# A change to a kernel

A Trainium2 kernel in raw Bass. Each change is traced through the code before it is run; then its result is given, and at the end why.

## The inputs

From the reference program:

~~~python
kernel_name = 'mk_adj_ffn_d1_adj_r2_a80c9a'
~~~

The reference program's inputs, by name, type and shape:

~~~text
x: float32 [128, 128, 128]
adj: int32 [128, 128, 128]
L0_gnn_a0: float32 [128, 1]
L0_gnn_a1: float32 [128, 1]
L0_gnn_a2: float32 [128, 1]
L0_gnn_a3: float32 [128, 1]
L0_gnn_bias: float32 [128]
L0_ffn_gate_w: float32 [128, 16]
L0_ffn_gate_b: float32 [16]
L0_ffn_w1: float32 [16, 128, 256]
L0_ffn_w2: float32 [16, 128, 256]
L0_ffn_w3: float32 [16, 256, 128]
~~~

## The kernel

This version passes the check below. Parts that the changes do not touch are left out, as marked.

~~~python
from contextlib import ExitStack
import concourse.bass as bass
from concourse import mybir
G, P, D = 128, 128, 128
E, HID = 16, 256
KINDS = 4
GB = 4
GROUPS = G // GB
EPS = 1e-5
NEG = -1.0e30
TOKENS = G * P
CAP = TOKENS + P
FULL_TILES = 2 * TOKENS // P
TILES = FULL_TILES + E - 1
DUMMY = E * CAP
XS_ROWS = DUMMY + E * P
# ... lines 17 to 23 stand in the diff
LAST = TILES - (TPG * (GROUPS - 1) - (E - 1))
LIST = TILES + LAST
DEPTH = 4
ALU = mybir.AluOpType
# ... lines 28 to 31 left out
U32 = mybir.dt.uint32
I32 = mybir.dt.int32
X = mybir.AxisListType.X
def build(nc, x, adj, a0, a1, a2, a3, bias, gate_w, gate_b, w1, w2, w3, out):
    xs = nc.dram_tensor("dispatched", [XS_ROWS, ROW], F32, kind="Internal").ap()
    y = nc.dram_tensor("expert_rows", [Y_ROWS, D], F32, kind="Internal").ap()
    with ExitStack() as ctx:
        def sb(name, shape, dt=F32):
            return ctx.enter_context(nc.sbuf_tensor(name, shape, dt))
        def ps(name):
            return ctx.enter_context(nc.psum_tensor(name, [P, 512], F32))
        def sem(name):
            return ctx.enter_context(nc.semaphore(name))
        xall = sb("xall", [P, G * D])
        w12 = sb("w12", [P, E * 2 * HID])
        w3s = sb("w3s", [P, E * 2 * D])
        adji = [sb(f"adji{b}", [P, GB * P], I32) for b in range(2)]
        adjb = sb("adjb", [P, GB * P], BF16)
        st = sb("st", [P, 2 * GB, 6])
        mv = sb("mv", [P, 2 * GB, 2])
# ... lines 52 to 58 stand in the diff
        mask = sb("mask", [P, KINDS, GB * P], U16)
        sel = sb("sel", [P, GB * P])
        lk = sb("lk", [P, GB * P])
        al = sb("al", [P, GB * P])
        hx = [sb(f"hx{b}", [P, 2 * GB * ROW]) for b in range(2)]
        h2T = sb("h2T", [P, GB * P])
        lg = sb("lg", [P, GB, E])
        lg2 = sb("lg2", [P, GB, E])
        eq = sb("eq", [P, GB, E])
        wq = sb("wq", [P, GB, E])
        oh1 = sb("oh1", [P, GB, E])
        oh2 = sb("oh2", [P, GB, E])
        m1 = sb("m1", [P, GB])
        m2 = sb("m2", [P, GB])
        mx = sb("mx", [P, GB])
        dlt = sb("dlt", [P, GB])
        th = sb("th", [P, GB])
        dsp = sb("dsp", [P, GB * E], BF16)
        pos = sb("pos", [P, GB, E])
        pm = sb("pm", [P, 2, GB, E])
        slotf = sb("slotf", [P, 2, GB])
        slot = [sb(f"slot{b}", [P, 2 * GB], U32) for b in range(2)]
        run = sb("run", [P, E])
# ... lines 82 to 87 left out
        padx = sb("padx", [P, E, ROW])
        padi = sb("padi", [P, E], I32)
        padi2 = sb("padi2", [P, E], I32)
        pslot = sb("pslot", [P, E], U32)
        basef = sb("basef", [1, E])
        cnti = sb("cnti", [1, E], I32)
        cnth = sb("cnth", [1, E], I32)
        full = sb("full", [1, E])
        done = sb("done", [1, E])
        new = sb("new", [1, E])
        pre = [sb(f"pre{i}", [1, 2 * E]) for i in range(2)]
        sx = sb("sx", [1, E])
        reg = sb("reg", [1, E + 1])
        dreg = sb("dreg", [1, E])
        cmp = sb("cmp", [1, LAST, E])
        pr = sb("pr", [1, LAST, E])
        ek = sb("ek", [1, LAST])
        rr = sb("rr", [1, LAST])
        cidx = sb("cidx", [1, LAST])
        cidx128 = sb("cidx128", [1, LAST])
        listE = sb("listE", [1, LIST], I32)
        listR = sb("listR", [1, LIST], I32)
        tailf = sb("tailf", [1, 1])
        taili = sb("taili", [1, 1], I32)
        ident = sb("ident", [P, P])
        identb = sb("identb", [P, P], BF16)
        tri = sb("tri", [P, P], BF16)
# ... lines 115 to 120 stand in the diff
        iop = sb("iop", [P, 1])
        bE = ctx.enter_context(nc.psum_tensor("bE", [P, 2, 512], F32))
        bT, bR, bH0, bH1, bXH, bO = [ps(n) for n in ("bT", "bR", "bH0", "bH1", "bXH", "bO")]
        bH = [bH0, bH1]
        adjTp = bR[:, 0:GB * P // 2].bitcast(BF16)
        s_x = [sem(f"x_landed{b}") for b in range(2)]
        s_adj = [sem(f"adj_landed{b}") for b in range(2)]
        s_w = sem("weights_landed")
        s_small = sem("small_landed")
        s_c = sem("pool_constants")
        s_cv = sem("dve_constants")
        s_pad0 = sem("pads_built")
        s_dummy = sem("dummy_tiles_stored")
        s_ln = sem("norm_steps")
        s_h = sem("h_written")
        s_adjb = sem("adj_cast")
        s_th = sem("h_transposed")
        s_sc = sem("h_scaled")
        s_adjT = sem("adjT_copied")
        s_mask = sem("masks")
        s_clr = sem("sel_cleared")
        s_e = sem("e_ready")
        s_sel = sem("e_selected")
        s_lk = sem("leaky")
# ... lines 145 to 151 stand in the diff
        s_h2T = sem("h2T_copied")
        s_lg = sem("logits")
        s_rt = sem("route_steps")
        s_gt = sem("gate_tanh")
        s_gate = sem("gates_written")
        s_pf = sem("prefix")
        s_so = sem("slot_steps")
        s_li = sem("list_steps")
        s_list = sem("list_appended")
        s_disp = [sem(f"dispatched{b}") for b in range(2)]
        s_padi = sem("pad_slots")
# ... lines 163 to 178 left out
        def wait(eng, s, count):
            if not isinstance(count, int) or count > 0:
                eng.wait_ge(s, count)
        def apart(eng):
# ... lines 183 to 207 stand in the diff
            with eng.Fori(LOOP[0], LOOP[1]) as s:
                walk(fn, s, LOOP[0], LOOP[1] - 1)
            for s in range(LOOP[1], LAST_S + 1):
                walk(fn, s, s, s)
        def has(s, c):
            return not isinstance(s, int) or 0 <= 2 * TPG * s + c < TILES
        def tile(s, c):
            return s * (2 * TPG) + c
# ... lines 216 to 221 stand in the diff
            x_g = x.rearrange("g p d -> p g d")
            adj_g = adj.rearrange("g i j -> i g j")
            def load_group(u, s, b):
                if isinstance(u, int) and u >= GROUPS:
                    return
                sp.dma_start(xall[:, bass.ds(u * (GB * D), GB * D)].rearrange("p (g d) -> p g d", g=GB),
                             x_g[:, bass.ds(u * GB, GB), :]).then_inc(s_x[b], 16)
# ... lines 229 to 245 left out
            sp.dma_start(xs[DUMMY:DUMMY + E * P, :].rearrange("(e p) r -> p e r", p=P), padx[:, :, :]).then_inc(s_dummy, 16)
            sp.wait_ge(s_dummy, 16)
            def body(step, s, b, c):
                u = s * 2 + b
                if step == "T1" and not (isinstance(s, int) and u + 2 >= GROUPS):
                    wait(sp, s_adjb, u + 1)
                    apart(sp)
# ... lines 253 to 263 stand in the diff
                    sp.dma_start(xg[c % RING][:, :], xs[bass.ds(row, P), :]).then_inc(s_xg[c % RING], 16)
            program(sp, body)
            yin = [w12[:, r * 1024:(r + 1) * 1024] for r in range(4)]
            y_g = y[0:2 * TOKENS, :].rearrange("(g p c) d -> p g (c d)", p=P, c=2)
            for r in range(YRING):
                last = max(t for t in range(TILES) if t % YRING == r)
                sp.wait_ge(s_y[r], 16 * (last // YRING + 1))
# ... lines 271 to 273 left out
            with sp.Fori(1, GROUPS // 4) as t:
                for r in range(4):
                    sp.wait_ge(s_a2, t * 4 + (r - 3))
                    sp.dma_start(yin[r].rearrange("p (g d) -> p g d", g=GB),
                                 y_g[:, bass.ds(t * (4 * GB) + r * GB, GB), :]).then_inc(s_yin[r], 16)
        @block.gpsimd
        def _(pool):
            nc.gpsimd.memset(ident[:, :], 0.0).then_inc(s_c, 1)
            nc.gpsimd.memset(identb[:, :], 0.0).then_inc(s_c, 1)
# ... lines 283 to 288 stand in the diff
                           allow_small_or_imprecise_dtypes=True).then_inc(s_c, 1)
            nc.gpsimd.iota(run[:, :], pattern=[[CAP, E]], base=0, channel_multiplier=0,
                           allow_small_or_imprecise_dtypes=True).then_inc(s_c, 1)
            nc.gpsimd.iota(basef[:, :], pattern=[[CAP, E]], base=0, channel_multiplier=0,
                           allow_small_or_imprecise_dtypes=True).then_inc(s_c, 1)
            nc.gpsimd.iota(cidx[:, :], pattern=[[1, LAST]], base=0, channel_multiplier=0,
                           allow_small_or_imprecise_dtypes=True).then_inc(s_c, 1)
            nc.gpsimd.iota(cidx128[:, :], pattern=[[P, LAST]], base=0, channel_multiplier=0,
                           allow_small_or_imprecise_dtypes=True).then_inc(s_c, 1)
            nc.gpsimd.iota(tok[:, :].rearrange("p (u c g) -> p u c g", c=2, g=GB),
# ... lines 299 to 332 stand in the diff
                            out=xs[:, :], out_offset=bass.IndirectOffsetOnAxis(ap=pslot[:, e:e + 1], axis=0),
                            in_=padx[:, e, :], in_offset=None).then_inc(s_pads, 16)
                if step == "F" and has(s, c - DEPTH):
                    o = c - DEPTH
                    wait(pool, s_yo, tile(s, o) + 1)
                    apart(pool)
                    nc.gpsimd.indirect_dma_start(
                        out=y[:, :],
                        out_offset=bass.IndirectOffsetOnAxis(ap=xg[o % RING][:, D:D + 1].bitcast(U32), axis=0),
                        in_=yo[o % YRING][:, :], in_offset=None).then_inc(s_y[o % YRING], 16)
# ... lines 343 to 357 stand in the diff
                    for g in range(GB):
                        last = nc.tensor.transpose(adjTp[:, g * P:(g + 1) * P], adjb[:, g * P:(g + 1) * P], identb[:, :])
                    last.then_inc(s_th, 1)
                if step in ("E01", "E23"):
                    wait(pe, s_sc, u + 1)
                    pair = 0 if step == "E01" else 1
                    wait(pe, s_sel, (u * 2 + pair) * KINDS)
                    for g in (2 * pair, 2 * pair + 1):
# ... lines 366 to 378 stand in the diff
                if step == "LOG":
                    wait(pe, s_h2T, u + 1)
                    wait(pe, s_adjT, (u + 2) if not (isinstance(s, int) and u + 1 >= GROUPS) else GROUPS)
                    for g in range(GB):
                        last = nc.tensor.matmul(bR[:, g * E:(g + 1) * E], h2T[:, g * P:(g + 1) * P], gw[:, :], start=True, stop=True)
                    last.then_inc(s_lg, 1)
                if step == "PREF":
# ... lines 386 to 391 left out
                    for g in range(GB):
                        last = nc.tensor.matmul(bR[:, 2 * n:2 * n + E], ones[:, :], dsp[:, g * E:(g + 1) * E],
                                                start=False, stop=(g == GB - 1), skip_group_check=True)
                    last.then_inc(s_pf, 1)
                if step == "F":
                    slot_f(s, b, c)
            def slot_f(s, b, c):
                u = s * 2 + b
                x_, h_, t_, o_ = c, c - 1, c - 3, c - DEPTH
# ... lines 401 to 408 stand in the diff
                        wait(pe, s_xg[x_ % RING], 16 * lap(s, x_, RING))
                        last = nc.tensor.transpose(bXH[:, 0:P], xg[x_ % RING][:, 0:D], ident[:, :])
                    if has(s, t_):
                        wait(pe, s_hid, tile(s, t_) + 1)
                        for h in range(2):
                            last = nc.tensor.transpose(bXH[:, (1 + h) * P:(2 + h) * P], hid[t_ % 2][:, h * P:(h + 1) * P], ident[:, :])
                    last.then_inc(s_tp, 1)
# ... lines 416 to 421 left out
                if has(s, o_):
# ... lines 423 to 425 left out
                    for h in range(2):
                        last = nc.tensor.matmul(bO[:, 0:D], xh[(c - 1) % 2][:, (1 + h) * P:(2 + h) * P],
                                                w3s[:, bass.ds(e * (2 * D) + h * D, D)], start=(h == 0), stop=(h == 1))
                    last.then_inc(s_o, 1)
            program(pe, body)
# ... lines 431 to 449 stand in the diff
                if step == "TANH":
# ... lines 451 to 457 stand in the diff
                if step == "F":
                    x_, h_, t_, o_ = c, c - 1, c - 3, c - DEPTH
                    if has(s, x_) or has(s, t_):
                        lo = 0 if has(s, x_) else P
                        hi = 3 * P if has(s, t_) else P
                        wait(act, s_tp, tile(s, c) + 1)
                        wait(act, s_hp, tile(s, c) - 1 if has(s, c - 2) else 0)
                        wait(act, s_o, tile(s, c) - 4)
                        nc.scalar.activation(xh[c % 2][:, lo:hi], bXH[:, lo:hi], ACT.Copy).then_inc(s_xh, 1)
                    if has(s, h_):
                        wait(act, s_hp, tile(s, h_) + 1)
                        wait(act, s_hid, tile(s, h_) - 1)
                        nc.scalar.activation(sl[h_ % 2][:, :], bH[h_ % 2][:, 0:HID], ACT.Silu).then_inc(s_sl, 1)
                    if has(s, o_):
                        wait(act, s_o, tile(s, o_) + 1)
# ... lines 473 to 478 stand in the diff
            with act.Fori(0, GROUPS // 4) as t:
                for r in range(4):
                    act.wait_ge(s_a2, t * 4 + (r + 1))
                    act.dma_start(out_g[:, bass.ds(t * (4 * GB) + r * GB, GB), :],
                                  yout[r].rearrange("p (g d) -> p g d", g=GB)).then_inc(s_out[r], 16)
            for r in range(4):
                act.wait_ge(s_out[r], 16 * (GROUPS // 4))
# ... lines 486 to 493 stand in the diff
            v.memset(pre[1][:, :], 0.0)
            v.memset(tailf[:, :], 0.0)
# ... lines 496 to 660 stand in the diff
                    dve.wait_ge(s_so, at + 1)
                    v.tensor_tensor(pm[:, 0, :, :], pos[:, :, :], oh1[:, :, :], ALU.mult).then_inc(s_so, 1)
                    v.tensor_tensor(pm[:, 1, :, :], pos[:, :, :], oh2[:, :, :], ALU.mult).then_inc(s_so, 1)
# ... lines 664 to 683 stand in the diff
                        wait(dve, s_sl, tile(s, h_) + 1)
# ... lines 685 to 692 stand in the diff
            def combine(t, r):
                dve.wait_ge(s_yin[r], t * 16 + 16)
                wait(dve, s_out[r], t * 16)
                xv = xall[:, bass.ds(t * (4 * GB * D) + r * GB * D, GB * D)].rearrange("p (g d) -> p g d", g=GB)
                v.tensor_tensor(yout[r], yin[r][:, :, 0, :], yin[r][:, :, 1, :], ALU.add).then_inc(s_a1, 1)
                dve.wait_ge(s_a1, t * 4 + (r + 1))
                v.tensor_tensor(yout[r], yout[r], xv, ALU.add).then_inc(s_a2, 1)
# ... lines 700 to 707 left out
def kernel(**inputs):
# ... lines 709 to 714 left out
    for name in _INS:
        a = _np.ascontiguousarray(inputs[name])
        arrays[f"in_{name}"] = a
        args.append(nc.dram_tensor(f"in_{name}", a.shape, _mybir.dt.from_np(a.dtype), kind="ExternalInput").ap())
# ... lines 719 to 722 left out
~~~

## The check

Each version is built for the chip and then run in the instruction-level simulator with its race detector on. The run must end, and the outputs must be finite and agree with the reference within bounds. A version can fail by a data race, a semaphore race, a deadlock, NaN or inf, wrong values, a read of memory that it has not written, or a refusal by the build. The simulator fills memory that was never written with NaN and refuses most reads of bytes that still belong to an earlier tile.

## Change 1, to the kernel above

~~~diff
--- before.py
+++ after.py
@@ -17,7 +17,7 @@
 Y_ROWS = 2 * TOKENS + 2 * E * P
 ROW = D + 2
 TPG = FULL_TILES // GROUPS
-LAG = 4
+LAG = 5
 RING = 16
 YRING = 8
 NEW = TPG + E - 1
@@ -52,7 +52,8 @@
         ve = sb("ve", [P, 2 * GB])
         rs = sb("rs", [P, 2 * GB])
         nt = sb("nt", [P, 2 * GB])
-        hN = sb("hN", [P, GB * D])
+        nmr = sb("nmr", [P, 2 * GB])
+        hN = [sb(f"hN{b}", [P, GB * D]) for b in range(2)]
         hT = sb("hT", [P, GB * P])
         sc = sb("sc", [P, GB, KINDS, P])
         adjT = sb("adjT", [P, GB * P], BF16)
@@ -115,6 +116,9 @@
         ones = sb("ones", [P, P], BF16)
         acol = sb("acol", [P, KINDS])
         biasr = sb("biasr", [P, D])
+        bres = sb("bres", [P, D])
+        bpart = sb("bpart", [P, D], BF16)
+        bias3 = sb("bias3", [P, GB * D], BF16)
         gw = sb("gw", [P, E])
         gbr = sb("gbr", [P, E])
         wt = sb("wt", [P, E])
@@ -145,7 +149,8 @@
         s_tanh = sem("tanh")
         s_al = sem("alpha")
         s_go = sem("gnn_out")
-        s_xb = sem("x_plus_bias")
+        s_bias = sem("bias_split_steps")
+        s_hx = sem("second_rows_copied")
         s_x1 = sem("x1_written")
         s_h2 = sem("h2_written")
         s_t2 = sem("h2_transposed")
@@ -183,25 +188,25 @@
             eng.sem_inc(s_apart, 1)
         def bc(ap, shape):
             return ap.to_broadcast(shape)
-        ORDER = ["ADJ", "F0", "T1", "LOG", "F1", "ROUTE", "MASK", "F2", "E01", "PREF", "F3", "SLOT", "E23",
-                 "F4", "D0", "TANH", "F5", "D1", "LIST", "OUT", "F6", "LN2", "F7", "T2"]
-        BEHIND = {"LOG", "ROUTE", "PREF", "SLOT", "LIST", "D0", "D1"}
+        ORDER = [("OUT", 1), ("F", 0), ("X1", 0), ("T1", 0), ("EVA", 0), ("F", 1), ("D0", 2), ("NA", 0), ("EVB", 0), ("F", 2),
+                 ("D1", 2), ("NB", 0), ("EVC", 0), ("F", 3), ("D2", 2), ("MASK", 0), ("E01", 0), ("H2", 1), ("T2", 1), ("F", 4),
+                 ("D3", 2), ("CP01", 0), ("H2T", 1), ("LOG", 1), ("HX", 1), ("H1", -1), ("E23", 0), ("F", 5), ("RA", 1),
+                 ("F", 6), ("RB", 1), ("TANH", 0), ("PREF", 1), ("F", 7), ("ADJ", -1), ("SLOT", 1)]
+        NORMS = ("X1", "NA", "NB")
         LAST_S = (TILES - 1 + DEPTH + TPG * LAG) // (2 * TPG)
         def walk(fn, s, first, last):
             for b in range(2):
-                for step in ORDER:
-                    if step[0] == "F":
-                        c = TPG * (b - LAG) + int(step[1:])
+                for step, back in ORDER:
+                    if step == "F":
+                        c = TPG * (b - LAG) + back
                         if 2 * TPG * last + c >= 0 and 2 * TPG * first + c < TILES + DEPTH:
                             fn("F", s, b, c)
                         continue
-                    lo, hi = 2 * first + b, 2 * last + b
-                    if step in BEHIND:
-                        if hi >= 1 and lo <= GROUPS:
-                            fn(step, s if b else s - 1, 1 - b, None)
-                    elif lo < GROUPS:
-                        fn(step, s, b, None)
-        LOOP = (3, GROUPS // 2 - 1)
+                    at = b - back
+                    lo, hi = 2 * first + at, 2 * last + at
+                    if hi >= 0 and lo < (GROUPS + 2 if step in NORMS else GROUPS):
+                        fn(step, s + at // 2 if at // 2 else s, at % 2, None)
+        LOOP = (4, GROUPS // 2 - 1)
         def program(eng, fn):
             for s in range(LOOP[0]):
                 walk(fn, s, s, s)
@@ -216,6 +221,8 @@
         def lap(s, c, ring):
             per = 2 * TPG // ring
             return s * per + (c // ring) + 1
+        NORM = 14
+        LI = 17
         hxv = [h[:, :].rearrange("p (c g r) -> p c g r", c=2, r=ROW) for h in hx]
         @block.sync
         def _(sp):
@@ -253,11 +260,11 @@
                     load_group(u + 2, s + 1, b)
                 if step == "F" and has(s, c):
                     if (c + TPG * LAG) % TPG == 0:
-                        if not (isinstance(s, int) and u - 1 > GROUPS):
-                            wait(sp, s_list, u - 1)
+                        if not (isinstance(s, int) and u - 2 > GROUPS):
+                            wait(sp, s_list, u - 2)
                             apart(sp)
-                            wait(sp, s_disp[b], s * (2 * GB * 16))
-                        if isinstance(s, int) and u == GROUPS + 1:
+                            wait(sp, s_disp[1 - b], (s - 1 + b) * (2 * GB * 16))
+                        if isinstance(s, int) and u == GROUPS + 2:
                             sp.wait_ge(s_pads, 16 * E)
                     row = sp.value_load(listR[0:1, bass.ds(tile(s, c), 1)], min_val=0, max_val=XS_ROWS - P)
                     wait(sp, s_y[c % YRING], 16 * lap(s, c - RING, YRING))
@@ -283,6 +290,7 @@
             nc.gpsimd.memset(tri[:, :], 1.0).then_inc(s_c, 1)
             nc.gpsimd.memset(ones[:, :], 1.0).then_inc(s_c, 1)
             nc.gpsimd.memset(padx[:, :, :], 0.0).then_inc(s_c, 1)
+            nc.gpsimd.memset(bias3[:, :], 0.0).then_inc(s_c, 1)
             nc.gpsimd.iota(wt[:, :], pattern=[[-1, E]], base=E, channel_multiplier=0,
                            allow_small_or_imprecise_dtypes=True).then_inc(s_c, 1)
             nc.gpsimd.iota(iop[:, :], pattern=[[0, 1]], base=0, channel_multiplier=1,
@@ -299,34 +307,29 @@
                            pattern=[[2 * P * GB, GROUPS], [1, 2], [2 * P, GB]], base=0, channel_multiplier=2).then_inc(s_c, 1)
             nc.gpsimd.iota(padi[:, :], pattern=[[P, E]], base=2 * TOKENS, channel_multiplier=1).then_inc(s_c, 1)
             nc.gpsimd.iota(padi2[:, :], pattern=[[P, E]], base=2 * TOKENS + E * P, channel_multiplier=1).then_inc(s_c, 1)
-            pool.wait_ge(s_c, 14)
+            pool.wait_ge(s_c, 15)
             nc.gpsimd.affine_select(out=ident[:, :], in_=ident[:, :], compare_op=ALU.not_equal, fill=1.0,
                                     base=0, pattern=[[-1, P]], channel_multiplier=1).then_inc(s_c, 1)
             nc.gpsimd.affine_select(out=identb[:, :], in_=identb[:, :], compare_op=ALU.not_equal, fill=1.0,
                                     base=0, pattern=[[-1, P]], channel_multiplier=1).then_inc(s_c, 1)
             nc.gpsimd.affine_select(out=tri[:, :], in_=tri[:, :], compare_op=ALU.is_gt, fill=0.0,
                                     base=0, pattern=[[1, P]], channel_multiplier=-1).then_inc(s_c, 1)
-            def dispatch(s, b, half):
-                u = s * 2 + b
-                if half == 0:
-                    pool.wait_ge(s_so, u * 6 + 6)
-                    pool.wait_ge(s_gate, u + 1)
-                    apart(pool)
-                for n in range(half * GB, half * GB + GB):
-                    nc.gpsimd.indirect_dma_start(
-                        out=xs[:, :], out_offset=bass.IndirectOffsetOnAxis(ap=slot[b][:, n:n + 1], axis=0),
-                        in_=hx[b][:, n * ROW:(n + 1) * ROW], in_offset=None).then_inc(s_disp[b], 16)
             def body(step, s, b, c):
                 u = s * 2 + b
-                if step == "ADJ":
+                if step == "T1":
                     wait(pool, s_lk, u)
                     apart(pool)
                     nc.gpsimd.memset(sel[:, :], NEG).then_inc(s_clr, 1)
-                if step == "D0":
-                    dispatch(s, b, 0)
-                if step == "D1":
-                    dispatch(s, b, 1)
-                if step == "LIST" and isinstance(s, int) and u == GROUPS - 1:
+                if step in ("D0", "D1", "D2", "D3"):
+                    if step == "D0":
+                        pool.wait_ge(s_hx, u + 1)
+                        pool.wait_ge(s_gate, u + 1)
+                        apart(pool)
+                    for n in range(2 * int(step[1]), 2 * int(step[1]) + 2):
+                        nc.gpsimd.indirect_dma_start(
+                            out=xs[:, :], out_offset=bass.IndirectOffsetOnAxis(ap=slot[b][:, n:n + 1], axis=0),
+                            in_=hx[b][:, n * ROW:(n + 1) * ROW], in_offset=None).then_inc(s_disp[b], 16)
+                if step == "NB" and isinstance(s, int) and u == GROUPS + 1:
                     pool.wait_ge(s_padi, 2)
                     for e in range(E):
                         nc.gpsimd.indirect_dma_start(
@@ -343,15 +346,15 @@
             program(pool, body)
         @block.tensor
         def _(pe):
-            pe.wait_ge(s_c, 17)
+            pe.wait_ge(s_c, 18)
             pe.wait_ge(s_small, 16 * 7)
             def body(step, s, b, c):
                 u = s * 2 + b
                 if step == "T1":
                     wait(pe, s_h, u + 1)
-                    wait(pe, s_h2T, u)
+                    wait(pe, s_x1, u)
                     for g in range(GB):
-                        last = nc.tensor.transpose(bT[:, g * P:(g + 1) * P], hN[:, g * D:(g + 1) * D], ident[:, :])
+                        last = nc.tensor.transpose(bT[:, g * P:(g + 1) * P], hN[b][:, g * D:(g + 1) * D], ident[:, :])
                     last.then_inc(s_th, 1)
                     wait(pe, s_adjb, u + 1)
                     wait(pe, s_so, u * 6 - 6)
@@ -366,13 +369,18 @@
                         nc.tensor.matmul(bE[:, g % 2, :], hT[:, g * P:(g + 1) * P], sc[:, g, :, :].rearrange("p k i -> p (k i)"),
                                          start=True, stop=True).then_inc(s_e, 1)
                 if step == "OUT":
+                    if isinstance(s, int) and u == 0:
+                        pe.wait_ge(s_bias, 8)
+                    wait(pe, s_h2T, u)
+                    nc.tensor.matmul(bT[:, :], ones[:, :], bias3[:, :], start=True, stop=False, skip_group_check=True)
                     wait(pe, s_al, u + 1)
                     for g in range(GB):
-                        last = nc.tensor.matmul(bT[:, g * D:(g + 1) * D], al[:, g * P:(g + 1) * P], hN[:, g * D:(g + 1) * D],
-                                                start=True, stop=True)
+                        last = nc.tensor.matmul(bT[:, g * D:(g + 1) * D], al[:, g * P:(g + 1) * P], hN[b][:, g * D:(g + 1) * D],
+                                                start=False, stop=True, skip_group_check=True)
                     last.then_inc(s_go, 1)
                 if step == "T2":
                     wait(pe, s_h2, u + 1)
+                    wait(pe, s_sc, (u + 2) if not (isinstance(s, int) and u + 1 >= GROUPS) else GROUPS)
                     for g in range(GB):
                         last = nc.tensor.transpose(bT[:, g * P:(g + 1) * P], hxv[b][:, 0, g, 0:D], ident[:, :])
                     last.then_inc(s_t2, 1)
@@ -401,8 +409,8 @@
                 if isinstance(s, int) and tile(s, c) == 0:
                     pe.wait_ge(s_w, 48)
                 if has(s, x_) or has(s, t_):
-                    if (c + TPG * LAG) % TPG == 0 and not (isinstance(s, int) and u - 1 > GROUPS):
-                        wait(pe, s_list, u - 1)
+                    if (c + TPG * LAG) % TPG == 0 and not (isinstance(s, int) and u - 2 > GROUPS):
+                        wait(pe, s_list, u - 2)
                     wait(pe, s_xh, tile(s, c))
                     last = None
                     if has(s, x_):
@@ -431,19 +439,39 @@
         @block.scalar
         def _(act):
             act.wait_ge(s_small, 16 * 7)
+            def apply(into, u, g, n):
+                return nc.scalar.activation(into, xall[:, bass.ds(u * (GB * D) + g * D, D)], ACT.Identity,
+                                            bias=nmr[:, n:n + 1], scale=rs[:, n:n + 1])
             def body(step, s, b, c):
                 u = s * 2 + b
-                if step == "T1":
-                    wait(act, s_th, u * 2 + 1)
-                    wait(act, s_e, u * GB)
-                    for k in range(KINDS):
+                if step in ("EVA", "EVB"):
+                    if step == "EVA":
+                        wait(act, s_th, u * 2 + 1)
+                        wait(act, s_e, u * GB)
+                    for k in ((0, 1) if step == "EVA" else (2, 3)):
                         nc.scalar.activation(sc[:, :, k, :], bT[:, :].rearrange("p (g i) -> p g i", g=GB), ACT.Copy,
                                              scale=acol[:, k:k + 1])
+                if step == "EVC":
                     nc.scalar.activation(hT[:, :], bT[:, :], ACT.Copy).then_inc(s_sc, 1)
                     wait(act, s_th, u * 2 + 2)
                     wait(act, s_mask, u)
                     nc.scalar.activation(adjT[:, :], adjTp[:, :], ACT.Copy).then_inc(s_adjT, 1)
-                if step == "ROUTE":
+                if step == "H2":
+                    act.wait_ge(s_ln, (u + 2) * NORM + NORM)
+                    wait(act, s_disp[b], s * (2 * GB * 16))
+                    for g in range(GB):
+                        last = apply(hxv[b][:, 0, g, 0:D], u, g, g)
+                    last.then_inc(s_h2, 1)
+                if step == "HX":
+                    wait(act, s_h2, u + 1)
+                    nc.scalar.activation(hxv[b][:, 1, :, 0:D], hxv[b][:, 0, :, 0:D], ACT.Copy).then_inc(s_hx, 1)
+                if step == "H1":
+                    wait(act, s_ln, u * NORM + NORM)
+                    wait(act, s_go, u - 1)
+                    for g in range(GB):
+                        last = apply(hN[b][:, g * D:(g + 1) * D], u, g, GB + g)
+                    last.then_inc(s_h, 1)
+                if step == "RB":
                     wait(act, s_rt, u * 14 + 14)
                     wait(act, s_gate, u)
                     nc.scalar.activation(th[:, :], dlt[:, :], ACT.Tanh, scale=0.5).then_inc(s_gt, 1)
@@ -451,7 +479,13 @@
                     wait(act, s_lk, u + 1)
                     wait(act, s_go, u)
                     nc.scalar.activation(al[:, :], lk[:, :], ACT.Tanh, scale=0.5).then_inc(s_tanh, 1)
-                if step == "T2":
+                    act.wait_ge(s_tanh, u + 1)
+                    nc.scalar.activation(al[:, :], al[:, :], ACT.Copy, bias=1.0).then_inc(s_al, 1)
+                if step == "ADJ":
+                    act.wait_ge(s_adj[b], s * 16 + 16)
+                    wait(act, s_th, u * 2)
+                    nc.scalar.activation(adjb[:, :], adji[b][:, :], ACT.Copy).then_inc(s_adjb, 1)
+                if step == "H2T":
                     wait(act, s_t2, u + 1)
                     wait(act, s_lg, u)
                     nc.scalar.activation(h2T[:, :], bT[:, :], ACT.Copy).then_inc(s_h2T, 1)
@@ -473,6 +507,8 @@
                         wait(act, s_y[o_ % YRING], 16 * (lap(s, o_, YRING) - 1))
                         nc.scalar.activation(yo[o_ % YRING][:, :], bO[:, 0:D], ACT.Copy,
                                              scale=xg[o_ % RING][:, D + 1:D + 2]).then_inc(s_yo, 1)
+            body("ADJ", 0, 0, None)
+            body("H1", 0, 0, None)
             program(act, body)
             yout = [w3s[:, r * 512:(r + 1) * 512] for r in range(4)]
             out_g = out.rearrange("g p d -> p g d")
@@ -486,8 +522,7 @@
         @block.vector
         def _(dve):
             v = nc.vector
-            LI = 17
-            dve.wait_ge(s_c, 17)
+            dve.wait_ge(s_c, 18)
             dve.wait_ge(s_small, 16 * 7)
             v.memset(done[:, :], 0.0)
             v.memset(pre[0][:, :], 0.0)
@@ -496,165 +531,232 @@
             v.memset(taili[:, :], 0).then_inc(s_cv, 1)
             v.tensor_copy(padx[:, :, D:D + 1].bitcast(U32), padi[:, :]).then_inc(s_pad0, 1)
             dve.wait_ge(s_cv, 1)
-            NORM = 13
-            def norm(at, lo, hi, src):
+            v.tensor_single_scalar(bres[:, :], biasr[:, :], 2.0, ALU.mult).then_inc(s_bias, 1)
+            for i in range(3):
+                dve.wait_ge(s_bias, 3 * i + 1 if i else 1)
+                v.tensor_copy(bpart[:, :], bres[:, :]).then_inc(s_bias, 1)
+                dve.wait_ge(s_bias, 3 * i + 2)
+                v.tensor_copy(bias3[32 * i:32 * i + 1, :].rearrange("p (g d) -> p g d", g=GB),
+                              bc(bpart[32 * i:32 * i + 1, None, :], [1, GB, D])).then_inc(s_bias, 1)
+                if i < 2:
+                    v.tensor_tensor(bres[:, :], bres[:, :], bpart[:, :], ALU.subtract).then_inc(s_bias, 1)
+                dve.wait_ge(s_bias, 3 * i + (4 if i < 2 else 3))
+            def norm(t, lo, hi):
+                at = t * NORM
                 apart(dve)
                 for g in range(lo, hi):
-                    last = v.bn_stats(st[:, g, :], src(g))
+                    last = v.bn_stats(st[:, g, :], rows(t - 2 if g < GB else t, g % GB))
                 last.then_inc(s_ln, 1)
+                yield
                 dve.wait_ge(s_ln, at + 1)
                 apart(dve)
                 for g in range(lo, hi):
                     last = v.bn_aggr(mv[:, g, :], st[:, g, :])
                 last.then_inc(s_ln, 1)
+                yield
+                V, R, T = ve[:, lo:hi], rs[:, lo:hi], nt[:, lo:hi]
                 dve.wait_ge(s_ln, at + 2)
-                V, R, T = ve[:, lo:hi], rs[:, lo:hi], nt[:, lo:hi]
                 v.tensor_single_scalar(V, mv[:, lo:hi, 1], EPS, ALU.add).then_inc(s_ln, 1)
+                yield
                 dve.wait_ge(s_ln, at + 3)
+                wait(dve, s_h, min(t, GROUPS) if isinstance(t, int) else t)
+                wait(dve, s_h2, t - 2)
                 v.tensor_scalar(R.bitcast(I32), V.bitcast(I32), -0.5, 1597463007.0, ALU.mult, ALU.add).then_inc(s_ln, 1)
-                dve.wait_ge(s_ln, at + 4)
+                yield
                 for i in range(3):
+                    dve.wait_ge(s_ln, at + 4 + 3 * i)
                     v.scalar_tensor_tensor(T, R, -0.5, R, ALU.mult, ALU.mult).then_inc(s_ln, 1)
+                    yield
                     dve.wait_ge(s_ln, at + 5 + 3 * i)
                     v.tensor_tensor(T, T, V, ALU.mult).then_inc(s_ln, 1)
+                    yield
                     dve.wait_ge(s_ln, at + 6 + 3 * i)
                     v.scalar_tensor_tensor(R, T, 1.5, R, ALU.add, ALU.mult).then_inc(s_ln, 1)
-                    dve.wait_ge(s_ln, at + 7 + 3 * i)
-            def apply(into, src, g, n):
-                return v.tensor_scalar(into, src, mv[:, n, 0:1], rs[:, n:n + 1], ALU.subtract, ALU.mult)
+                    yield
+                dve.wait_ge(s_ln, at + 13)
+                v.scalar_tensor_tensor(nmr[:, lo:hi], mv[:, lo:hi, 0], -1.0, R, ALU.mult, ALU.mult).then_inc(s_ln, 1)
+                yield
             def rows(u, g):
                 return xall[:, bass.ds(u * (GB * D) + g * D, D)]
-            def first_norm(u):
-                wait(dve, s_go, u)
-                for g in range(GB):
-                    last = apply(hN[:, g * D:(g + 1) * D], rows(u, g), g, GB + g)
-                last.then_inc(s_h, 1)
-                dve.wait_ge(s_h, u + 1)
-                xu = xall[:, bass.ds(u * (GB * D), GB * D)].rearrange("p (g d) -> p g d", g=GB)
-                v.tensor_tensor(xu, xu, bc(biasr[:, None, :], [P, GB, D]), ALU.add).then_inc(s_xb, 1)
             def one_hot_of_max(src, m, oh, base):
+                dve.wait_ge(s_rt, base)
                 v.tensor_reduce(m[:, :], src[:, :, :], X, ALU.max).then_inc(s_rt, 1)
+                yield
                 dve.wait_ge(s_rt, base + 1)
                 v.tensor_tensor(eq[:, :, :], src[:, :, :], bc(m[:, :, None], [P, GB, E]), ALU.is_equal).then_inc(s_rt, 1)
+                yield
                 dve.wait_ge(s_rt, base + 2)
                 v.tensor_tensor(wq[:, :, :], eq[:, :, :], bc(wt[:, None, :], [P, GB, E]), ALU.mult).then_inc(s_rt, 1)
+                yield
                 dve.wait_ge(s_rt, base + 3)
                 v.tensor_reduce(mx[:, :], wq[:, :, :], X, ALU.max).then_inc(s_rt, 1)
+                yield
                 dve.wait_ge(s_rt, base + 4)
                 v.tensor_tensor(oh[:, :, :], wq[:, :, :], bc(mx[:, :, None], [P, GB, E]), ALU.is_equal).then_inc(s_rt, 1)
-                dve.wait_ge(s_rt, base + 5)
+                yield
             def append(u, final):
                 n = LAST if final else NEW
                 at = u * LI
+                wait(dve, s_so, u * 6 + 6)
+                wait(dve, s_li, at)
                 v.tensor_tensor(cnti[:, :], run[0:1, :], basef[:, :], ALU.subtract).then_inc(s_li, 1)
+                yield
                 dve.wait_ge(s_li, at + 1)
                 if final:
                     v.tensor_single_scalar(cnti[:, :], cnti[:, :], P - 1, ALU.add).then_inc(s_cv, 1)
                     dve.wait_ge(s_cv, 2)
                 v.tensor_single_scalar(cnth[:, :], cnti[:, :], 7, ALU.arith_shift_right).then_inc(s_li, 1)
+                yield
                 dve.wait_ge(s_li, at + 2)
                 v.tensor_copy(full[:, :], cnth[:, :]).then_inc(s_li, 1)
+                yield
                 dve.wait_ge(s_li, at + 3)
                 v.tensor_tensor(pre[0][:, E:2 * E], full[:, :], done[:, :], ALU.subtract).then_inc(s_li, 1)
+                yield
                 dve.wait_ge(s_li, at + 4)
                 v.tensor_copy(new[:, :], pre[0][:, E:2 * E])
                 for i in range(4):
                     d = 1 << i
+                    dve.wait_ge(s_li, at + 4 + i)
                     v.tensor_tensor(pre[1 - i % 2][:, E:2 * E], pre[i % 2][:, E:2 * E], pre[i % 2][:, E - d:2 * E - d],
                                     ALU.add).then_inc(s_li, 1)
-                    dve.wait_ge(s_li, at + 5 + i)
+                    yield
                 S = pre[0][:, E:2 * E]
+                dve.wait_ge(s_li, at + 8)
                 v.tensor_tensor(sx[:, :], new[:, :], S, ALU.subtract).then_inc(s_li, 1)
+                v.tensor_tensor(cmp[:, 0:n, :], bc(cidx[:, 0:n, None], [1, n, E]), bc(S[:, None, :], [1, n, E]), ALU.is_ge)
+                v.tensor_scalar(reg[:, E:E + 1], S[:, E - 1:E], -float(P), float(DUMMY), ALU.mult, ALU.add)
+                yield
                 dve.wait_ge(s_li, at + 9)
                 v.tensor_tensor(sx[:, :], sx[:, :], done[:, :], ALU.add).then_inc(s_li, 1)
-                v.tensor_tensor(cmp[:, 0:n, :], bc(cidx[:, 0:n, None], [1, n, E]), bc(S[:, None, :], [1, n, E]), ALU.is_ge)
+                yield
                 dve.wait_ge(s_li, at + 10)
-                v.scalar_tensor_tensor(reg[:, 0:E], sx[:, :], float(P), basef[:, :], ALU.mult, ALU.add)
-                v.tensor_scalar(reg[:, E:E + 1], S[:, E - 1:E], -float(P), float(DUMMY), ALU.mult, ALU.add).then_inc(s_li, 1)
+                v.scalar_tensor_tensor(reg[:, 0:E], sx[:, :], float(P), basef[:, :], ALU.mult, ALU.add).then_inc(s_li, 1)
+                v.tensor_reduce(ek[:, 0:n], cmp[:, 0:n, :], X, ALU.add)
+                yield
                 dve.wait_ge(s_li, at + 11)
                 v.tensor_tensor(dreg[:, :], reg[:, 1:E + 1], reg[:, 0:E], ALU.subtract).then_inc(s_li, 1)
-                v.tensor_reduce(ek[:, 0:n], cmp[:, 0:n, :], X, ALU.add)
+                yield
                 dve.wait_ge(s_li, at + 12)
                 v.tensor_tensor(pr[:, 0:n, :], cmp[:, 0:n, :], bc(dreg[:, None, :], [1, n, E]), ALU.mult).then_inc(s_li, 1)
+                yield
                 dve.wait_ge(s_li, at + 13)
                 v.tensor_reduce(rr[:, 0:n], pr[:, 0:n, :], X, ALU.add).then_inc(s_li, 1)
+                yield
                 tail = dve.value_load(taili[0:1, 0:1], min_val=0, max_val=TILES)
                 v.tensor_scalar(listE[:, bass.ds(tail, n)], ek[:, 0:n], float(E - 1), None, ALU.min)
+                v.tensor_copy(done[:, :], full[:, :]).then_inc(s_li, 1)
+                v.tensor_tensor(tailf[:, :], tailf[:, :], S[:, E - 1:E], ALU.add).then_inc(s_li, 1)
                 dve.wait_ge(s_li, at + 14)
                 v.scalar_tensor_tensor(listR[:, bass.ds(tail, n)], rr[:, 0:n], reg[:, 0:1], cidx128[:, 0:n],
                                        ALU.add, ALU.add).then_inc(s_list, 1)
-                v.tensor_copy(done[:, :], full[:, :]).then_inc(s_li, 1)
-                v.tensor_tensor(tailf[:, :], tailf[:, :], S[:, E - 1:E], ALU.add).then_inc(s_li, 1)
+                yield
                 dve.wait_ge(s_li, at + 16)
                 v.tensor_copy(taili[:, :], tailf[:, :]).then_inc(s_li, 1)
-                dve.wait_ge(s_li, at + 17)
+                yield
+            def select(s, b, pair):
+                u = s * 2 + b
+                at = (u * 2 + pair) * KINDS
+                wait(dve, s_mask, u + 1)
+                wait(dve, s_clr, u + 1)
+                wait(dve, s_e, u * GB + 2 * pair + 2)
+                into = sel[:, pair * 2 * P:(pair + 1) * 2 * P].rearrange("p (g i) -> p g i", g=2)
+                for k in range(KINDS):
+                    if k:
+                        dve.wait_ge(s_sel, at + k)
+                    apart(dve)
+                    v.copy_predicated(into, mask[:, k, pair * 2 * P:(pair + 1) * 2 * P].rearrange("p (g i) -> p g i", g=2),
+                                      bE[:, :, k * P:(k + 1) * P]).then_inc(s_sel, 1)
+                    yield
+                if pair == 1:
+                    dve.wait_ge(s_sel, at + KINDS)
+                    wait(dve, s_tanh, u)
+                    v.scalar_tensor_tensor(lk[:, :], sel[:, :], 0.2, sel[:, :], ALU.mult, ALU.max).then_inc(s_lk, 1)
+                    yield
+            def route(s, b):
+                u = s * 2 + b
+                at = u * 14
+                wait(dve, s_lg, u + 1)
+                wait(dve, s_rt, at)
+                v.tensor_tensor(lg[:, :, :], bR[:, 0:GB * E].rearrange("p (g e) -> p g e", g=GB),
+                                bc(gbr[:, None, :], [P, GB, E]), ALU.add).then_inc(s_rt, 1)
+                yield
+                yield from one_hot_of_max(lg, m1, oh1, at + 1)
+                dve.wait_ge(s_rt, at + 6)
+                v.scalar_tensor_tensor(lg2[:, :, :], oh1[:, :, :], NEG, lg[:, :, :], ALU.mult, ALU.add).then_inc(s_rt, 1)
+                yield
+                yield from one_hot_of_max(lg2, m2, oh2, at + 7)
+                dve.wait_ge(s_rt, at + 12)
+                wait(dve, s_pf, u)
+                v.tensor_tensor(dsp[:, :].rearrange("p (g e) -> p g e", g=GB), oh1[:, :, :], oh2[:, :, :], ALU.add).then_inc(s_rt, 1)
+                v.tensor_tensor(dlt[:, :], m1[:, :], m2[:, :], ALU.subtract).then_inc(s_rt, 1)
+                yield
+            def in_turn(chains, steps=1000):
+                for _ in range(steps):
+                    for chain in list(chains):
+                        if next(chain, chain) is chain:
+                            chains.remove(chain)
+            lists, norms, routes, picks = [], [], [], []
             def body(step, s, b, c):
                 u = s * 2 + b
-                xu = xall[:, bass.ds(u * (GB * D), GB * D)] if step in ("ADJ", "LN2") else None
-                if step == "ADJ":
-                    dve.wait_ge(s_adj[b], s * 16 + 16)
-                    wait(dve, s_th, u * 2)
-                    v.tensor_copy(adjb[:, :], adji[b][:, :]).then_inc(s_adjb, 1)
+                if step == "X1":
+                    if not (isinstance(s, int) and u < 2):
+                        lists.append(append(u - 2, isinstance(s, int) and u - 2 == GROUPS - 1))
+                    has_2 = not (isinstance(s, int) and not 0 <= u - 1 < GROUPS)
+                    has_1 = not (isinstance(s, int) and u + 1 >= GROUPS)
+                    if has_2:
+                        dve.wait_ge(s_go, u)
+                        xu = xall[:, bass.ds((u - 1) * (GB * D), GB * D)]
+                        v.scalar_tensor_tensor(xu, bT[:, :], 0.5, xu, ALU.mult, ALU.add).then_inc(s_x1, 1)
+                    in_turn(lists, 1)
+                    if has_1:
+                        dve.wait_ge(s_x[1 - b], (s + b) * 16 + 16)
+                    if has_2:
+                        dve.wait_ge(s_x1, u)
+                    if has_1 or has_2:
+                        norms.append(norm(u + 1, 0 if has_2 else GB, 2 * GB if has_1 else GB))
+                        in_turn(norms, 1)
+                if step == "NA":
+                    both = lists + norms
+                    in_turn(both, 7)
+                    lists[:] = [x_ for x_ in lists if x_ in both]
+                if step == "NB":
+                    both = lists + norms
+                    in_turn(both, 6)
+                    lists[:] = [x_ for x_ in lists if x_ in both]
+                    in_turn(norms)
+                    if isinstance(s, int) and u == GROUPS + 1:
+                        in_turn(lists)
+                        dve.wait_ge(s_dummy, 16)
+                        v.tensor_copy(padx[:, :, D:D + 1].bitcast(U32), padi2[:, :]).then_inc(s_padi, 1)
+                        v.tensor_scalar(pslot[:, :], run[:, :], iop[:, 0:1], None, ALU.add).then_inc(s_padi, 1)
                 if step == "MASK":
                     wait(dve, s_adjT, u + 1)
                     for k in range(KINDS):
                         last = v.tensor_single_scalar(mask[:, k, :], adjT[:, :], float(k + 1), ALU.is_equal)
                     last.then_inc(s_mask, 1)
-                if step in ("E01", "E23"):
-                    wait(dve, s_mask, u + 1)
-                    wait(dve, s_clr, u + 1)
-                    pair = 0 if step == "E01" else 1
-                    at = (u * 2 + pair) * KINDS
-                    wait(dve, s_e, u * GB + 2 * pair + 2)
-                    into = sel[:, pair * 2 * P:(pair + 1) * 2 * P].rearrange("p (g i) -> p g i", g=2)
-                    for k in range(KINDS):
-                        if k:
-                            dve.wait_ge(s_sel, at + k)
-                        apart(dve)
-                        v.copy_predicated(into, mask[:, k, pair * 2 * P:(pair + 1) * 2 * P].rearrange("p (g i) -> p g i", g=2),
-                                          bE[:, :, k * P:(k + 1) * P]).then_inc(s_sel, 1)
-                    if step == "E23":
-                        dve.wait_ge(s_sel, at + KINDS)
-                        wait(dve, s_tanh, u)
-                        v.scalar_tensor_tensor(lk[:, :], sel[:, :], 0.2, sel[:, :], ALU.mult, ALU.max).then_inc(s_lk, 1)
+                if step == "CP01":
+                    in_turn([select(s, b, 0)] + lists)
+                if step == "HX":
+                    in_turn(lists)
+                    lists.clear()
+                if step == "E23":
+                    picks.append(select(s, b, 1))
+                if step == "RA":
+                    routes.append(route(s, b))
+                    in_turn(picks + routes, 4)
+                if step == "RB":
+                    in_turn(picks + routes)
+                    picks.clear()
+                    routes.clear()
                 if step == "TANH":
-                    wait(dve, s_tanh, u + 1)
-                    v.tensor_single_scalar(al[:, :], al[:, :], 1.0, ALU.add).then_inc(s_al, 1)
-                if step == "LN2":
-                    wait(dve, s_go, u + 1)
-                    wait(dve, s_xb, u + 1)
-                    v.scalar_tensor_tensor(xu, bT[:, :], 0.5, xu, ALU.mult, ALU.add).then_inc(s_x1, 1)
-                    more = not (isinstance(s, int) and u + 1 >= GROUPS)
-                    if more:
-                        dve.wait_ge(s_x[1 - b], (s + b) * 16 + 16)
-                    dve.wait_ge(s_x1, u + 1)
-                    norm((u + 1) * NORM, 0, 2 * GB if more else GB, lambda g: rows(u, g))
+                    in_turn(picks)
+                    picks.clear()
+                if step == "SLOT":
+                    at = u * 6
                     wait(dve, s_disp[b], s * (2 * GB * 16))
-                    for g in range(GB):
-                        last = apply(hxv[b][:, 0, g, 0:D], rows(u, g), g, g)
-                    last.then_inc(s_h2, 1)
                     v.tensor_copy(hxv[b][:, :, :, D:D + 1].rearrange("p c g r -> p (c g) r").bitcast(U32),
                                   tok[:, bass.ds(u * (2 * GB), 2 * GB)])
-                    if more:
-                        first_norm(u + 1)
-                    dve.wait_ge(s_h2, u + 1)
-                    v.tensor_copy(hxv[b][:, 1, :, 0:D], hxv[b][:, 0, :, 0:D])
-                if step == "ROUTE":
-                    at = u * 14
-                    wait(dve, s_lg, u + 1)
-                    wait(dve, s_rt, at)
-                    v.tensor_tensor(lg[:, :, :], bR[:, 0:GB * E].rearrange("p (g e) -> p g e", g=GB),
-                                    bc(gbr[:, None, :], [P, GB, E]), ALU.add).then_inc(s_rt, 1)
-                    dve.wait_ge(s_rt, at + 1)
-                    one_hot_of_max(lg, m1, oh1, at + 1)
-                    v.scalar_tensor_tensor(lg2[:, :, :], oh1[:, :, :], NEG, lg[:, :, :], ALU.mult, ALU.add).then_inc(s_rt, 1)
-                    dve.wait_ge(s_rt, at + 7)
-                    one_hot_of_max(lg2, m2, oh2, at + 7)
-                    wait(dve, s_pf, u)
-                    v.tensor_tensor(dsp[:, :].rearrange("p (g e) -> p g e", g=GB), oh1[:, :, :], oh2[:, :, :], ALU.add).then_inc(s_rt, 1)
-                    v.tensor_tensor(dlt[:, :], m1[:, :], m2[:, :], ALU.subtract).then_inc(s_rt, 1)
-                if step == "SLOT":
-                    at = u * 6
                     wait(dve, s_pf, u + 1)
                     v.tensor_tensor(pos[:, :, :], bR[:, GB * E:2 * GB * E].rearrange("p (g e) -> p g e", g=GB),
                                     bc(run[:, None, :], [P, GB, E]), ALU.add).then_inc(s_so, 1)
@@ -664,20 +766,14 @@
                     v.tensor_tensor(run[:, :], run[:, :], bR[:, 2 * GB * E:2 * GB * E + E], ALU.add).then_inc(s_so, 1)
                     dve.wait_ge(s_so, at + 3)
                     v.tensor_reduce(slotf[:, :, :], pm[:, :, :, :], X, ALU.add).then_inc(s_so, 1)
-                    dve.wait_ge(s_so, at + 5)
-                    wait(dve, s_disp[b], s * (2 * GB * 16))
-                    v.tensor_copy(slot[b][:, :], slotf[:, :, :].rearrange("p c g -> p (c g)")).then_inc(s_so, 1)
                     wait(dve, s_gt, u + 1)
                     v.tensor_scalar(hxv[b][:, 0, :, D + 1], th[:, :], 0.5, 0.5, ALU.mult, ALU.add)
-                    v.tensor_scalar(hxv[b][:, 1, :, D + 1], th[:, :], -0.5, 0.5, ALU.mult, ALU.add).then_inc(s_gate, 1)
-                if step == "LIST":
-                    dve.wait_ge(s_so, u * 6 + 6)
-                    final = isinstance(s, int) and u == GROUPS - 1
-                    append(u, final)
-                    if final:
-                        dve.wait_ge(s_dummy, 16)
-                        v.tensor_copy(padx[:, :, D:D + 1].bitcast(U32), padi2[:, :]).then_inc(s_padi, 1)
-                        v.tensor_scalar(pslot[:, :], run[:, :], iop[:, 0:1], None, ALU.add).then_inc(s_padi, 1)
+                    v.tensor_scalar(hxv[b][:, 1, :, D + 1], th[:, :], -0.5, 0.5, ALU.mult, ALU.add)
+                    dve.wait_ge(s_so, at + 5)
+                    v.tensor_copy(slot[b][:, :], slotf[:, :, :].rearrange("p c g -> p (c g)")).then_inc(s_so, 1)
+                    dve.wait_ge(s_so, at + 6)
+                    apart(dve)
+                    dve.sem_inc(s_gate, 1)
                 if step == "F":
                     h_ = c - 1
                     if has(s, h_):
@@ -685,8 +781,7 @@
                         wait(dve, s_tp, tile(s, h_) + 2)
                         v.tensor_tensor(hid[h_ % 2][:, :], sl[h_ % 2][:, :], bH[h_ % 2][:, HID:2 * HID], ALU.mult).then_inc(s_hid, 1)
             dve.wait_ge(s_x[0], 16)
-            norm(0, GB, 2 * GB, lambda g: rows(0, g - GB))
-            first_norm(0)
+            in_turn([norm(0, GB, 2 * GB)])
             program(dve, body)
             yin = [w12[:, r * 1024:(r + 1) * 1024].rearrange("p (g c d) -> p g c d", g=GB, c=2) for r in range(4)]
             yout = [w3s[:, r * 512:(r + 1) * 512].rearrange("p (g d) -> p g d", g=GB) for r in range(4)]
~~~

### Trace

1. Hunks in order.
 - LAG 4→5.
 - nmr is new, and hN is doubled.
 - bres, bpart and bias3 are new.
 - s_xb goes; s_bias and s_hx come.
 - ORDER becomes (step, back) pairs, walk is rewritten, LOOP is (4, 15), NORM is 14.
 - SP: list and dispatch waits move one group back.
 - Pool: one more memset, so s_c goes 14→15 and 17→18; dispatch is split into D0..D3.
 - PE: T1 waits s_x1; OUT seeds bT with a bias matmul; T2 waits s_sc.
 - ScalarE takes the normalization (H1, H2), HX, ADJ and the +1 on al.
 - VectorE: norm, append, select and route become generators that in_turn interleaves.

2. Constants: TPG = 8, GROUPS = 32, TILES = 271, LAST = 38, LAST_S = 314//16 = 19. At s=4, b=0 the oldest slot is 64-40-4 = tile 20. At s=14, b=1 the newest is 224-32+7 = 199, so `has` returning True inside the loop is right. The largest group that `walk` hands to a step there is 30 (H1 from b=1), and SP's T1 loads at most group 31, so no last-group case falls inside the loop.

3. Is the list long enough for LAG 5? n appended groups guarantee 8n-15 full tiles. F at iteration u needs 8(u-5)+8 = 8u-32; `s_list, u - 2` gives 8u-31. At u=33: 233 against 232. At u=34 all 32 appends are in, and `u == GROUPS + 2` adds s_pads. The next append writes listR from 8u-31 or later, while reads reach 8u-33, so they are disjoint.

4. Dispatch wait: the newest listed group is u-3, parity 1-b. Its count in that buffer is s-1 for b=0 and s for b=1, which is `(s - 1 + b) * 128`. Group u-4 was covered one iteration earlier. A later group cannot fill the count: H2 and SLOT wait for the full s_disp[b] before rewriting hx[b] and slot[b].

5. Generator counts. norm yields 14 times: X1 1, NA 7, NB 6; it increments s_ln 14 times (4+9+1). append's increments: 4+4, then sx, sx, reg, dreg, pr, rr = 14, done 15, tailf 16, taili 17 = LI. It yields 16 times; X1, NA and NB use 14, CP01 finishes it, and HX clears the list. In iteration 32 CP01 does not run, but HX (group 31) finishes append(30). In iteration 33 NB has `in_turn(lists)`. So lists, norms, picks and routes are empty at each loop edge.

6. Hazards inside append: `new` and `cmp` have no increment, yet each is followed in VectorE's FIFO by an incrementing instruction waited on later (at+5 and at+9). `ek` precedes dreg's increment 12, and listE follows the wait for 13. listR waits at+14, rr's increment; done and tailf come after rr in the strict FIFO. value_load of taili follows `wait(dve, s_li, at)`.

7. Indices of norm: X1 in iteration u builds t=u+1 from rows(u-1) and rows(u+1). H1(u) waits u*14+14 and H2(u) waits (u+2)*14+14; both match. Is rs or nmr overwritten while ScalarE still reads? Before R the code waits s_h ≥ t (H1(t-1)) and s_h2 ≥ t-2 (H2(t-3)), the exact readers of norm t-1. The nmr write follows R. At t=33, min gives 32 and s_h2 asks 31, both reachable.

8. Bias split: s_bias runs 1; 2,3,4; 5,6,7; 8,9. PE waits only `s_bias, 8`, while the third bias3 row is increment 9. Can OUT(0) read row 64 early? VectorE's loop ends with a wait for 9, and only then comes norm(0), whose s_ln 14 lets ScalarE run H1(0), whose s_h lets PE run T1(0), which precedes OUT(0) on PE. The count is one short, but this chain orders the write. The other rows are zero from Pool's memset, behind s_c 18. Starts 0, 32 and 64 are legal and each copy has one input. Three bf16 parts of 2·bias summed by ones, then times 0.5, give the bias.

9. Accumulation in bT: the seed covers 512 fp32, one bank, with start=True. The Trainium skill's PSUM page says this clears the bank's bits and sets them where written, and a later matmul without it adds. The four al matmuls use start=False, so they add. Nothing else starts a group in bT before X1 reads it: T1(u) waits `s_x1, u`.

10. Who else holds bT when the seed is written? OUT(u-1) waits s_h2T ≥ u-1, so H2T(u-2) has read. For OUT(0) that count is 0; E01(0), earlier on PE, waited s_sc ≥ 1, after EVC's hT copy, the last read. T2(u-1) waits s_sc u+1, so EVC(u) is done; group 31 uses GROUPS.

11. bR: T1(u)'s adjacency transposes wait s_so 6(u-1), i.e. SLOT(u-2). LOG(u-1) waits s_adjT u+1, the current EVC. SLOT(u-1) ends iteration u before the next T1's count 6u. PREF's waits are left out.

12. hN[b]: H1(u+1) waits s_go ≥ u, so OUT(u-1), last reader of that parity, is done. adjb: ADJ(u+1) waits s_th 2u+2, both transposes of u. al: TANH waits s_go u; the in-place +1 waits s_tanh. adji reload waits s_adjb u+1, now ScalarE's read.

13. hx and gates: Pool waits s_hx and s_gate. s_gate is a sequencer increment; is the data done? It follows a wait for s_so at+6, the slot copy, which comes after the tok and gate writes in FIFO. T2 and HX reads precede reuse through the dispatch chain.

14. Route: 1+5+1+5+2 = 14 increments, matching at+6 and at+12. dlt is safe because SLOT(u-1) waited s_gt. In RA, four rounds do the four predicated copies and four route steps; s_e 4u+4 needs only s_sel (2u+1)*4 from CP01, already issued.

15. Deadlock walk for a middle iteration: OUT → X1 → T1 → EVA..EVC → MASK; NB → H2 → T2 → H2T → LOG; E01 → CP01 → E23 → RA/RB → TANH and PREF → SLOT. Each wait points to an earlier ORDER step or iteration, or to work of the same step, as in `RB` and `F`. First trips: ADJ(0) and H1(0) are issued before the program. Tail: append(31) and the pads fall in iteration 33, used from 34.

16. Space grows by about 3.8 KiB to some 195 KiB, under 208. ScalarE reading int32 into bf16 and Copy with a constant bias use the engine's affine; the Trainium skill does not spell out int32 input for ACTIVATE, and small integers are exact in fp32.

17. Forecast: no fault was found. The riskiest access is the seed matmul's read of bias3 under the short count of 8, closed by the wait for 9 ahead of norm(0) and the s_ln → s_h chain. A pass is expected, with leftover risk in the hidden PREF lines and the density of the reordering.

Verdict before the run: it passes the check (chance of passing: 79 in 100).

### Result

The version passed the check.

## Why change 1 passed

A near version deadlocked:

~~~text
DeadlockException: Deadlock detected!
simulate(): machine quiescent with 5 timeline(s) still parked — deadlock:
  The program has branches, so an instruction said to be still to come may never run.
  Core 0: DVE is stuck at I-13861 (EventSemaphore, just before kernel.py:564): h_written (Sem111) is 32 and must be >= 33. Everything found on this core that adds to it has run; ACT I-10298 (Activation, kernel.py:443) is the last in program order.
[cut]
~~~

From that version to this one:

~~~diff
--- before.py
+++ after.py
@@ -560,5 +560,5 @@
                 yield
                 dve.wait_ge(s_ln, at + 3)
-                wait(dve, s_h, t)
+                wait(dve, s_h, min(t, GROUPS) if isinstance(t, int) else t)
                 wait(dve, s_h2, t - 2)
                 v.tensor_scalar(R.bitcast(I32), V.bitcast(I32), -0.5, 1597463007.0, ALU.mult, ALU.add).then_inc(s_ln, 1)
~~~

The near version broke in the last trip of `norm`. `X1` runs for u = 0 to 33, but a norm is appended only when `has_1` or `has_2` holds. The last is therefore at u = 32, giving t = u + 1 = 33. `H1` is the only step that adds to `s_h`: `body("H1", 0, 0, None)` plus `H1` for groups 1 to 31 makes 32 increments.

This version asks `min(t, GROUPS) if isinstance(t, int) else t`, which is 32 at t = 33. The near version asks `wait(dve, s_h, t)`, which is 33. Its message says exactly this: `h_written` "is 32 and must be >= 33", with the last ScalarE Activation that adds to it already run. VectorE then parks for ever and the rest follow.

The cap loses no ordering. At t = 33 the earlier reader of `rs` and `nmr` on the `H1` side is `H1(31)`, whose increment is the 32nd. The paired `wait(dve, s_h2, t - 2)` asks 31, met by `H2(30)` one iteration earlier. In the loop t is at most 30, so the uncapped form is met there. The rule comes from the code and the message: a wait may not exceed the increments its semaphore will ever get.

On a chip. No chip run of this version is shown, and a pass in the simulator leaves that open.

The trace in hindsight. The forecast was right. Step 7 decided it: "At t=33, min gives 32 and s_h2 asks 31, both reachable" names the cap that the near version lacks.

Step 6 is false in one number: "(at+5 and at+9)". Increment at+9 belongs to the first `sx` instruction, issued before `cmp`. The increment after `cmp` is at+10, which `reg[:, 0:E]` waits for just before `ek` reads `cmp`; the order holds.

Step 16's "some 195 KiB" rests on left-out lines; its growth recounts to 3872 bytes. The pass settles, for the checker, its int32 ACTIVATE doubt and the unprinted `PREF` waits. It also agrees with step 8: nine increments of `s_bias`, a wait for 8, and the chain through `norm(0)` ordering the ninth.

To carry over. When a software-pipelined stage runs past the last group, compute each wait's count on those extra trips and compare it with the total increments the producer issues. Where the count is capped, check that the cap still covers the last reader.
